# A change to a kernel

A Trainium2 kernel in Tile for eight cores. Each change is traced through the code before it is run; then its result is given, and at the end why.

## The inputs

From the reference program:

~~~python
kernel_name = 'mk_xattn_ffn_d1_seqx_r4_e438a9'
~~~

The reference program's inputs, by name, type and shape, before any split over the cores:

~~~text
x: bfloat16 [8, 512, 256]
ctx_1024: bfloat16 [8, 512, 256]
L0_xattn_Wq: bfloat16 [256, 256]
L0_xattn_bq: bfloat16 [256]
L0_xattn_Wk: bfloat16 [256, 256]
L0_xattn_bk: bfloat16 [256]
L0_xattn_Wv: bfloat16 [256, 256]
L0_xattn_bv: bfloat16 [256]
L0_xattn_gamma: bfloat16 [256]
L0_xattn_beta: bfloat16 [256]
L0_ffn_gate_w: bfloat16 [8, 256]
L0_ffn_expert_w: bfloat16 [8, 256, 256]
~~~

## The kernel

This version passes the check below.

~~~python
from concourse import mybir
BF = mybir.dt.bfloat16
F32 = mybir.dt.float32
I32 = mybir.dt.int32
ALU = mybir.AluOpType
AF = mybir.ActivationFunctionType
ET = mybir.EngineType
def input_shard_spec():
    sp = (("core_a", "core_b", "hbm"), None, None)
    return {"x": sp, "ctx_1024": sp}
def kernel(tc, ins, outs):
    nc = tc.nc
    with (
        tc.sbuf_pool(name="const", bufs=1) as cp,
        tc.sbuf_pool(name="work", bufs=2) as wp,
        tc.sbuf_pool(name="ptile", bufs=4) as pp,
        tc.psum_pool(name="spsum", bufs=2) as sp,
        tc.psum_pool(name="apsum", bufs=1) as ap_,
        tc.psum_pool(name="mpsum", bufs=3) as mp,
        tc.manual_schedule(engines={ET.Pool}),
    ):
        _body(tc, nc, ins, outs[0], cp, wp, pp, sp, ap_, mp)
def _body(tc, nc, ins, out, cp, wp, pp, sp, ap_, mp):
    x, ctx = ins["x"], ins["ctx_1024"]
    x_sb = cp.tile([128, 4, 256], BF, name="x_sb")
    ctxT = cp.tile([128, 2, 512], BF, name="ctxT")
    wk = cp.tile([128, 2, 256], BF, name="wk")
    wq = cp.tile([128, 2, 256], BF, name="wq")
    wkT = cp.tile([128, 2, 256], BF, name="wkT")
    wqT = cp.tile([128, 2, 256], BF, name="wqT")
    wvT = cp.tile([128, 2, 256], BF, name="wvT")
    weT = cp.tile([128, 2, 2048], BF, name="weT")
    rows = cp.tile([1, 3, 256], BF, name="rows")
    gb = cp.tile([128, 2, 256], BF, name="gb")
    gw = cp.tile([8, 256], BF, name="gw")
    xr = x[0].rearrange("(c p) f -> p c f", p=128)
    nc.sync.dma_start(out=x_sb[:, 0, :], in_=xr[:, 0, :])
    nc.scalar.dma_start(out=wk[:], in_=ins["L0_xattn_Wk"][:, :].rearrange("(b p) i -> p b i", p=128))
    nc.sync.dma_start_transpose(out=ctxT[:], in_=ctx[0])
    nc.scalar.dma_start(out=wq[:], in_=ins["L0_xattn_Wq"][:, :].rearrange("(b p) i -> p b i", p=128))
    nc.scalar.dma_start(out=x_sb[:, 1:4, :], in_=xr[:, 1:4, :])
    nc.sync.dma_start_transpose(out=wvT[:], in_=ins["L0_xattn_Wv"][:, :])
    nc.sync.dma_start_transpose(out=weT[:], in_=ins["L0_ffn_expert_w"][:, :, :].rearrange("e f h -> (e f) h"))
    onesm = cp.tile([128, 128], BF, name="onesm")
    ident = cp.tile([128, 128], BF, name="ident")
    negI = cp.tile([128, 128], BF, name="negI")
    mhalf = cp.tile([128, 1], F32, name="mhalf")
    iota8 = cp.tile([128, 8], F32, name="iota8")
    iotai = cp.tile([128, 9], I32, name="iotai")
    pbit = cp.tile([128, 1], I32, name="pbit")
    mask = cp.tile([128, 2], F32, name="mask")
    V = cp.tile([128, 4, 16, 32], BF, name="V")
    nc.vector.memset(onesm[:], 1.0)
    nc.gpsimd.affine_select(out=ident[:], in_=onesm[:], compare_op=ALU.is_equal, fill=0.0, base=0, pattern=[[-1, 128]], channel_multiplier=1)
    for i, n in enumerate(("L0_xattn_bk", "L0_xattn_bq", "L0_xattn_bv")):
        nc.gpsimd.dma_start(out=rows[:, i, :], in_=ins[n][:].unsqueeze(0))
    nc.gpsimd.iota(iotai[:, 0:8], [[1, 8]], base=0, channel_multiplier=0)
    nc.gpsimd.iota(iotai[:, 8:9], [[0, 1]], base=0, channel_multiplier=1)
    nc.vector.memset(mhalf[:], -0.5)
    nc.vector.tensor_scalar(out=pbit[:], in0=iotai[:, 8:9], scalar1=16, scalar2=None, op0=ALU.bitwise_and)
    nc.vector.tensor_scalar(out=mask[:, 1:2], in0=pbit[:], scalar1=1.0 / 16.0, scalar2=None, op0=ALU.mult)
    nc.vector.tensor_scalar(out=mask[:, 0:1], in0=pbit[:], scalar1=-1.0 / 16.0, scalar2=1.0, op0=ALU.mult, op1=ALU.add)
    nc.gpsimd.memset(V[:], 0.0)
    nc.gpsimd.memset(V[:, :, :, 16:17], 1.0)
    nc.gpsimd.dma_start(out=gw[:], in_=ins["L0_ffn_gate_w"][:, :])
    nc.gpsimd.dma_start(out=gb[:, 0, :], in_=ins["L0_xattn_gamma"][:].unsqueeze(0).to_broadcast([128, 256]))
    nc.gpsimd.dma_start(out=gb[:, 1, :], in_=ins["L0_xattn_beta"][:].unsqueeze(0).to_broadcast([128, 256]))
    xb = cp.tile([128, 4, 256], BF, name="xb")
    for c in range(4):
        nc.gpsimd.tensor_tensor(out=xb[:, c, :], in0=x_sb[:, c, :], in1=gb[:, 1, :], op=ALU.add)
    st1 = cp.tile([128, 4, 6], F32, name="st1")
    mv1 = cp.tile([128, 4, 2], F32, name="mv1")
    rs1 = cp.tile([128, 4], F32, name="rs1")
    xn = cp.tile([128, 4, 256], BF, name="xn")
    epsb = cp.tile([128, 1], F32, name="epsb")
    nc.vector.memset(epsb[:], 1e-5)
    nc.scalar.activation(out=mask[:, 0:1], in_=mask[:, 0:1], func=AF.Identity) if False else None
    def ln1(cs):
        lo, hi = cs[0], cs[-1] + 1
        for c in cs:
            nc.vector.bn_stats(st1[:, c, :], x_sb[:, c, :])
            nc.vector.bn_aggr(mv1[:, c, :], st1[:, c, :])
        nc.scalar.activation(out=rs1[:, lo:hi], in_=mv1[:, lo:hi, 1], func=AF.Ln, bias=epsb[:], scale=1.0)
        nc.scalar.activation(out=rs1[:, lo:hi], in_=rs1[:, lo:hi], func=AF.Exp, scale=-0.5)
        for c in cs:
            nc.vector.tensor_scalar(out=xn[:, c, :], in0=x_sb[:, c, :], scalar1=mv1[:, c, 0:1], scalar2=rs1[:, c : c + 1], op0=ALU.subtract, op1=ALU.mult)
    KT = cp.tile([128, 2, 512], BF, name="KT")
    QT = cp.tile([128, 2, 2, 512], BF, name="QT")
    xnT = cp.tile([128, 2, 512], BF, name="xnT")
    biasc = cp.tile([128, 4], F32, name="biasc")
    bqm = cp.tile([128, 2, 2], F32, name="bqm")
    gT = cp.tile([128, 2, 8], BF, name="gT")
    def wtr(dst, src, eng):
        ps = mp.tile([128, 2, 2, 128], BF, name="mT", tag="m")
        for kb in range(2):
            for b in range(2):
                nc.tensor.transpose(ps[:, kb, b, :], src[:, b, kb * 128 : (kb + 1) * 128], ident[:])
        if eng == "act":
            nc.scalar.activation(out=dst[:], in_=ps[:].rearrange("p k b o -> p k (b o)"), func=AF.Copy)
        else:
            nc.vector.tensor_copy(dst[:], ps[:].rearrange("p k b o -> p k (b o)"))
    def biases():
        bps = mp.tile([128, 512], F32, name="m")
        for i in range(2):
            for b in range(2):
                j = 2 * i + b
                nc.tensor.matmul(bps[:, j : j + 1], lhsT=rows[:, i, b * 128 : (b + 1) * 128], rhs=onesm[0:1, 0:1], start=True, stop=True, skip_group_check=True)
        nc.vector.tensor_copy(biasc[:], bps[:, 0:4])
        for b in range(2):
            nc.vector.tensor_scalar(out=bqm[:, b, :], in0=mask[:], scalar1=biasc[:, 2 + b : 3 + b], scalar2=None, op0=ALU.mult)
    def gates():
        gps = mp.tile([128, 512], F32, name="m")
        for b in range(2):
            nc.tensor.matmul(gps[:, b * 8 : b * 8 + 8], lhsT=gw[:, b * 128 : (b + 1) * 128], rhs=ident[0:8, 0:8], start=True, stop=True, skip_group_check=True)
        nc.vector.tensor_copy(gT[:], gps[:, 0:16].rearrange("p (b e) -> p b e", b=2))
        nc.vector.tensor_scalar(out=negI[:], in0=ident[:], scalar1=-1.0 / 256.0, scalar2=None, op0=ALU.mult)
    def kproj(b, k0, kn, eng):
        ps = mp.tile([128, 512], F32, name="m")
        for kb in range(2):
            nc.tensor.matmul(ps[:, 0:kn], lhsT=wkT[:, kb, b * 128 : (b + 1) * 128], rhs=ctxT[:, kb, k0 : k0 + kn], start=kb == 0, stop=kb == 1)
        if eng == "act":
            nc.scalar.activation(out=KT[:, b, k0 : k0 + kn], in_=ps[:, 0:kn], func=AF.Identity, bias=biasc[:, b : b + 1], scale=1.0)
        else:
            nc.vector.tensor_scalar(out=KT[:, b, k0 : k0 + kn], in0=ps[:, 0:kn], scalar1=biasc[:, b : b + 1], scalar2=None, op0=ALU.add)
    def xtr(cs):
        n = len(cs)
        ps = mp.tile([128, 2, 512], BF, name="mT2", tag="m")
        for i, c in enumerate(cs):
            for kb in range(2):
                nc.tensor.transpose(ps[:, kb, i * 128 : (i + 1) * 128], xn[:, c, kb * 128 : (kb + 1) * 128], ident[:])
        nc.vector.tensor_copy(xnT[:, :, cs[0] * 128 : (cs[-1] + 1) * 128], ps[:, :, 0 : n * 128])
    def qproj(b, q0, qn, eng0):
        ps = mp.tile([128, 512], F32, name="m")
        for kb in range(2):
            nc.tensor.matmul(ps[:, 0:qn], lhsT=wqT[:, kb, b * 128 : (b + 1) * 128], rhs=xnT[:, kb, q0 : q0 + qn], start=kb == 0, stop=kb == 1)
        for par in range(2):
            if eng0 == "act" and par == 0:
                nc.scalar.activation(out=QT[:, b, par, q0 : q0 + qn], in_=ps[:, 0:qn], func=AF.Identity, bias=bqm[:, b, par : par + 1], scale=mask[:, par : par + 1])
            else:
                nc.vector.tensor_scalar(out=QT[:, b, par, q0 : q0 + qn], in0=ps[:, 0:qn], scalar1=mask[:, par : par + 1], scalar2=bqm[:, b, par : par + 1], op0=ALU.mult, op1=ALU.add)
    def vproj(kc):
        ps = mp.tile([128, 512], F32, name="m")
        for kb in range(2):
            nc.tensor.matmul(ps[:, 0:256], lhsT=ctxT[:, kb, kc * 128 : (kc + 1) * 128], rhs=wvT[:, kb, :], start=kb == 0, stop=False)
        nc.tensor.matmul(ps[:, 0:256], lhsT=onesm[0:1, :], rhs=rows[:, 2, :], start=False, stop=True)
        nc.vector.tensor_copy(V[:, kc, :, 0:16], ps[:, 0:256].rearrange("p (h d) -> p h d", h=16))
    def qk_exp(c, kcs, q0, qn):
        b = c // 2
        S = sp.tile([128, 2, len(kcs), 2, qn], F32, name="S")
        for kk, kc in enumerate(kcs):
            for par in range(2):
                for gi in range(2):
                    g = 2 * (c % 2) + gi
                    nc.tensor.matmul(
                        S[:, gi, kk, par, :],
                        lhsT=KT[32 * g : 32 * g + 32, b, kc * 128 : (kc + 1) * 128],
                        rhs=QT[32 * g : 32 * g + 32, b, par, q0 : q0 + qn],
                        start=True, stop=True, skip_group_check=True,
                        tile_position=(32 * g, 0),
                    )
        P = pp.tile([128, 2, len(kcs), 2, qn], BF, name="P")
        nc.scalar.activation(out=P[:], in_=S[:], func=AF.Exp)
        return P
    def pv(acc, P, c, kcs, q0, qn):
        for kk, kc in enumerate(kcs):
            for hl in range(4):
                gi, par = hl // 2, hl % 2
                nc.tensor.matmul(acc[32 * hl : 32 * hl + 32, q0 : q0 + qn], lhsT=V[:, kc, 4 * c + hl, :], rhs=P[:, gi, kk, par, :], start=kc == 0, stop=kc == 3, tile_position=(0, 32 * hl), skip_group_check=True)
    def post(c, acc):
        zt = wp.tile([128, 16, 32], F32, name="zt")
        nc.vector.transpose(zt[:], acc[:].rearrange("p (r q) -> p q r", q=16))
        rec = wp.tile([128, 16], F32, name="rec")
        nc.vector.reciprocal(rec[:], zt[:, :, 16])
        z = wp.tile([128, 16, 16], BF, name="z")
        nc.vector.tensor_tensor(out=z[:], in0=zt[:, :, 0:16], in1=rec[:].unsqueeze(2).to_broadcast([128, 16, 16]), op=ALU.mult)
        y = wp.tile([128, 256], BF, name="y")
        nc.vector.tensor_tensor(out=y[:], in0=z[:].rearrange("p h d -> p (h d)"), in1=xn[:, c, :], op=ALU.add)
        s1 = wp.tile([128, 6], F32, name="s1")
        m1 = wp.tile([128, 2], F32, name="m1")
        r1 = wp.tile([128, 1], F32, name="r1")
        nc.vector.bn_stats(s1[:], y[:])
        nc.vector.bn_aggr(m1[:], s1[:])
        nc.vector.tensor_scalar_add(r1[:], m1[:, 1:2], 1e-5)
        nc.gpsimd.tensor_tensor(out=r1[:], in0=r1[:], in1=mhalf[:], op=ALU.pow)
        t = wp.tile([128, 256], F32, name="t")
        nc.vector.scalar_tensor_tensor(out=t[:], in0=y[:], scalar=m1[:, 0:1], in1=gb[:, 0, :], op0=ALU.subtract, op1=ALU.mult)
        x2 = wp.tile([128, 256], BF, name="x2")
        sm = wp.tile([128, 1], BF, name="sm")
        with nc.allow_low_precision(reason="row sum feeds a bf16 matmul operand"):
            nc.vector.scalar_tensor_tensor(out=x2[:], in0=t[:], scalar=r1[:], in1=xb[:, c, :], op0=ALU.mult, op1=ALU.add, accum_out=sm[:])
        ps = mp.tile([128, 512], F32, name="m")
        for kb in range(2):
            sl = ps[:, kb * 128 : (kb + 1) * 128]
            nc.tensor.matmul(sl, lhsT=x2[:, kb * 128 : (kb + 1) * 128], rhs=ident[:], start=True, stop=False, skip_group_check=True)
            nc.tensor.matmul(sl, lhsT=sm[:].to_broadcast([128, 128]), rhs=negI[:], start=False, stop=True, skip_group_check=True)
        x2T = wp.tile([128, 2, 128], BF, name="x2T")
        nc.vector.tensor_copy(x2T[:], ps[:, 0:256].rearrange("p (k q) -> p k q", k=2))
        gps = mp.tile([128, 512], F32, name="m")
        for kb in range(2):
            nc.tensor.matmul(gps[:, 0:8], lhsT=x2T[:, kb, :], rhs=gT[:, kb, :], start=kb == 0, stop=kb == 1)
        sc = wp.tile([128, 8], F32, name="sc")
        mx = wp.tile([128, 8], F32, name="mx")
        ix = wp.tile([128, 8], mybir.dt.uint32, name="ix")
        oh = wp.tile([128, 8], F32, name="oh")
        nc.vector.tensor_copy(sc[:], gps[:, 0:8])
        nc.vector.max(mx[:], sc[:])
        nc.vector.max_index(ix[:], mx[:], sc[:])
        nc.vector.tensor_scalar(out=oh[:], in0=iota8[:], scalar1=ix[:, 0:1], scalar2=None, op0=ALU.is_equal)
        s2 = wp.tile([128, 6], F32, name="s2")
        m2 = wp.tile([128, 2], F32, name="m2")
        r2 = wp.tile([128, 1], F32, name="r2")
        nc.vector.bn_stats(s2[:], x2[:])
        nc.vector.bn_aggr(m2[:], s2[:])
        nc.vector.tensor_scalar_add(r2[:], m2[:, 1:2], 1e-5)
        nc.gpsimd.tensor_tensor(out=r2[:], in0=r2[:], in1=mhalf[:], op=ALU.pow)
        sel = mp.tile([128, 512], F32, name="m")
        nc.tensor.matmul(sel[:, 0:256], lhsT=ident[:], rhs=x2[:], start=True, stop=False)
        for n in range(4):
            eps_ = mp.tile([128, 512], F32, name="m")
            for kb in range(2):
                nc.tensor.matmul(eps_[:], lhsT=x2T[:, kb, :], rhs=weT[:, kb, n * 512 : (n + 1) * 512], start=kb == 0, stop=kb == 1)
            tmp = wp.tile([128, 2, 256], BF, name="tmp")
            nc.vector.tensor_tensor(out=tmp[:], in0=eps_[:].rearrange("p (e f) -> p e f", e=2), in1=oh[:, 2 * n : 2 * n + 2].unsqueeze(2).to_broadcast([128, 2, 256]), op=ALU.mult)
            for i in range(2):
                nc.tensor.matmul(sel[:, 0:256], lhsT=ident[:], rhs=tmp[:, i, :], start=False, stop=(n == 3 and i == 1))
        mr = wp.tile([128, 1], F32, name="mr")
        xq = wp.tile([128, 256], BF, name="xq")
        nc.vector.tensor_tensor(out=mr[:], in0=m2[:, 0:1], in1=r2[:], op=ALU.mult)
        nc.vector.tensor_scalar(out=xq[:], in0=x2[:], scalar1=mr[:], scalar2=None, op0=ALU.subtract)
        o = wp.tile([128, 256], BF, name="o")
        nc.vector.scalar_tensor_tensor(out=o[:], in0=sel[:, 0:256], scalar=r2[:], in1=xq[:], op0=ALU.mult, op1=ALU.add)
        every = wp.tile([128, 8, 256], BF, name="every")
        with tc.collective(replica_groups=[list(range(8))], shared_outs=[every[:]], sems=1) as cc:
            (recv,) = cc.sems
            cc.remote_dma_broadcast_einops(every[:], o[:], remote_sem=recv, repeat="R p f -> S p R f")
            cc.wait_inc(recv, 16, acquire=[every[:]])
        nc.sync.dma_start(out=out[:, c * 128 : (c + 1) * 128, :].rearrange("r p f -> p r f"), in_=every[:])
    wtr(wkT, wk, "act")
    biases()
    ln1([0])
    wtr(wqT, wq, "act")
    kproj(0, 0, 256, "act")
    xtr([0])
    qproj(0, 0, 128, "act")
    ln1([1, 2, 3])
    tiles = [(0, (2 * kp, 2 * kp + 1), qq * 128, 128) for qq in range(4) for kp in range(2)]
    tiles += [(c, (kc,), qh * 256, 256) for c in range(1, 4) for qh in range(2) for kc in range(4)]
    accs = {}
    pend = []
    def drain_pv():
        P, (c, kcs, q0, qn) = pend.pop(0)
        if c not in accs:
            accs[c] = ap_.tile([128, 512], F32, name="acc")
        pv(accs[c], P, c, kcs, q0, qn)
        if kcs[-1] == 3 and q0 + qn == 512:
            post(c, accs[c])
    for n, (c, kcs, q0, qn) in enumerate(tiles):
        if n == 1:
            pass
        P = qk_exp(c, kcs, q0, qn)
        if n == 0:
            kproj(0, 256, 256, "dve")
            xtr([1, 2, 3])
            qproj(0, 128, 384, "dve")
            for kc in range(4):
                vproj(kc)
        if n == 3:
            iota8f = nc.vector.tensor_copy(iota8[:], iotai[:, 0:8])
            gates()
            kproj(1, 0, 512, "dve")
            qproj(1, 0, 512, "dve")
        pend.append((P, (c, kcs, q0, qn)))
        if len(pend) > 1:
            drain_pv()
    drain_pv()
~~~

## The check

Each version is built for the chip and then run in the instruction-level simulator with its race detector on. The run must end, and the outputs must be finite and agree with the reference within bounds. A version can fail by a data race, a semaphore race, a deadlock, NaN or inf, wrong values, a read of memory that it has not written, or a refusal by the build. The simulator fills memory that was never written with NaN and refuses most reads of bytes that still belong to an earlier tile. Tile gives a tile its slot at its first write; tiles of one tag take their slots in the order in which the code first writes them, while other ready work may be reordered; a deadlock over slots is found when the kernel is built. The race detector takes semaphore waits and drains, with what follows from them, as order. Queue order serves between TensorE's matmuls and transposes, except in the row-tile case below; on another engine it does not order a compute instruction's write after an earlier compute instruction's read, whatever the distance. It also counts as data races, when nothing orders them, two engines on one PSUM bank and 32-partition quadrant, reads included; two matmuls from different row tiles of one tiling mode into one bank and quadrant; and two Pool instructions in which different Q7 cores both read or both write the same 16 partitions, the cores being counted from each operand's start partition. A wait on an engine's compute instruction covers its earlier compute instructions. Most reads of SBUF or PSUM bytes last written under another tensor's name are refused, padding included.

## Change 1, to the kernel above

~~~diff
--- before.py
+++ after.py
@@ -2,9 +2,9 @@
 BF = mybir.dt.bfloat16
 F32 = mybir.dt.float32
 I32 = mybir.dt.int32
+U32 = mybir.dt.uint32
 ALU = mybir.AluOpType
 AF = mybir.ActivationFunctionType
-ET = mybir.EngineType
 def input_shard_spec():
     sp = (("core_a", "core_b", "hbm"), None, None)
     return {"x": sp, "ctx_1024": sp}
@@ -13,19 +13,18 @@
     with (
         tc.sbuf_pool(name="const", bufs=1) as cp,
         tc.sbuf_pool(name="work", bufs=2) as wp,
-        tc.sbuf_pool(name="ptile", bufs=4) as pp,
+        tc.sbuf_pool(name="ptile", bufs=8) as pp,
         tc.psum_pool(name="spsum", bufs=2) as sp,
         tc.psum_pool(name="apsum", bufs=1) as ap_,
-        tc.psum_pool(name="mpsum", bufs=3) as mp,
-        tc.manual_schedule(engines={ET.Pool}),
+        tc.psum_pool(name="xpsum", bufs=1) as xp,
+        tc.psum_pool(name="mpsum", bufs=2) as mp,
+        tc.manual_schedule(),
     ):
-        _body(tc, nc, ins, outs[0], cp, wp, pp, sp, ap_, mp)
-def _body(tc, nc, ins, out, cp, wp, pp, sp, ap_, mp):
+        _body(tc, nc, ins, outs[0], cp, wp, pp, sp, ap_, xp, mp)
+def _body(tc, nc, ins, out, cp, wp, pp, sp, ap_, xp, mp):
     x, ctx = ins["x"], ins["ctx_1024"]
     x_sb = cp.tile([128, 4, 256], BF, name="x_sb")
     ctxT = cp.tile([128, 2, 512], BF, name="ctxT")
-    wk = cp.tile([128, 2, 256], BF, name="wk")
-    wq = cp.tile([128, 2, 256], BF, name="wq")
     wkT = cp.tile([128, 2, 256], BF, name="wkT")
     wqT = cp.tile([128, 2, 256], BF, name="wqT")
     wvT = cp.tile([128, 2, 256], BF, name="wvT")
@@ -34,156 +33,169 @@
     gb = cp.tile([128, 2, 256], BF, name="gb")
     gw = cp.tile([8, 256], BF, name="gw")
     xr = x[0].rearrange("(c p) f -> p c f", p=128)
-    nc.sync.dma_start(out=x_sb[:, 0, :], in_=xr[:, 0, :])
-    nc.scalar.dma_start(out=wk[:], in_=ins["L0_xattn_Wk"][:, :].rearrange("(b p) i -> p b i", p=128))
+    nc.scalar.dma_start(out=x_sb[:, 0, :], in_=xr[:, 0, :])
     nc.sync.dma_start_transpose(out=ctxT[:], in_=ctx[0])
-    nc.scalar.dma_start(out=wq[:], in_=ins["L0_xattn_Wq"][:, :].rearrange("(b p) i -> p b i", p=128))
+    nc.scalar.dma_start_transpose(out=wkT[:], in_=ins["L0_xattn_Wk"][:, :])
+    nc.scalar.dma_start_transpose(out=wqT[:], in_=ins["L0_xattn_Wq"][:, :])
     nc.scalar.dma_start(out=x_sb[:, 1:4, :], in_=xr[:, 1:4, :])
     nc.sync.dma_start_transpose(out=wvT[:], in_=ins["L0_xattn_Wv"][:, :])
     nc.sync.dma_start_transpose(out=weT[:], in_=ins["L0_ffn_expert_w"][:, :, :].rearrange("e f h -> (e f) h"))
-    onesm = cp.tile([128, 128], BF, name="onesm")
+    onesm = cp.tile([128, 512], BF, name="onesm")
     ident = cp.tile([128, 128], BF, name="ident")
     negI = cp.tile([128, 128], BF, name="negI")
-    mhalf = cp.tile([128, 1], F32, name="mhalf")
     iota8 = cp.tile([128, 8], F32, name="iota8")
     iotai = cp.tile([128, 9], I32, name="iotai")
     pbit = cp.tile([128, 1], I32, name="pbit")
     mask = cp.tile([128, 2], F32, name="mask")
     V = cp.tile([128, 4, 16, 32], BF, name="V")
-    nc.vector.memset(onesm[:], 1.0)
-    nc.gpsimd.affine_select(out=ident[:], in_=onesm[:], compare_op=ALU.is_equal, fill=0.0, base=0, pattern=[[-1, 128]], channel_multiplier=1)
-    for i, n in enumerate(("L0_xattn_bk", "L0_xattn_bq", "L0_xattn_bv")):
-        nc.gpsimd.dma_start(out=rows[:, i, :], in_=ins[n][:].unsqueeze(0))
-    nc.gpsimd.iota(iotai[:, 0:8], [[1, 8]], base=0, channel_multiplier=0)
-    nc.gpsimd.iota(iotai[:, 8:9], [[0, 1]], base=0, channel_multiplier=1)
-    nc.vector.memset(mhalf[:], -0.5)
-    nc.vector.tensor_scalar(out=pbit[:], in0=iotai[:, 8:9], scalar1=16, scalar2=None, op0=ALU.bitwise_and)
-    nc.vector.tensor_scalar(out=mask[:, 1:2], in0=pbit[:], scalar1=1.0 / 16.0, scalar2=None, op0=ALU.mult)
-    nc.vector.tensor_scalar(out=mask[:, 0:1], in0=pbit[:], scalar1=-1.0 / 16.0, scalar2=1.0, op0=ALU.mult, op1=ALU.add)
-    nc.gpsimd.memset(V[:], 0.0)
-    nc.gpsimd.memset(V[:, :, :, 16:17], 1.0)
-    nc.gpsimd.dma_start(out=gw[:], in_=ins["L0_ffn_gate_w"][:, :])
-    nc.gpsimd.dma_start(out=gb[:, 0, :], in_=ins["L0_xattn_gamma"][:].unsqueeze(0).to_broadcast([128, 256]))
-    nc.gpsimd.dma_start(out=gb[:, 1, :], in_=ins["L0_xattn_beta"][:].unsqueeze(0).to_broadcast([128, 256]))
     xb = cp.tile([128, 4, 256], BF, name="xb")
-    for c in range(4):
-        nc.gpsimd.tensor_tensor(out=xb[:, c, :], in0=x_sb[:, c, :], in1=gb[:, 1, :], op=ALU.add)
     st1 = cp.tile([128, 4, 6], F32, name="st1")
     mv1 = cp.tile([128, 4, 2], F32, name="mv1")
     rs1 = cp.tile([128, 4], F32, name="rs1")
     xn = cp.tile([128, 4, 256], BF, name="xn")
-    epsb = cp.tile([128, 1], F32, name="epsb")
-    nc.vector.memset(epsb[:], 1e-5)
-    nc.scalar.activation(out=mask[:, 0:1], in_=mask[:, 0:1], func=AF.Identity) if False else None
-    def ln1(cs):
-        lo, hi = cs[0], cs[-1] + 1
-        for c in cs:
-            nc.vector.bn_stats(st1[:, c, :], x_sb[:, c, :])
-            nc.vector.bn_aggr(mv1[:, c, :], st1[:, c, :])
-        nc.scalar.activation(out=rs1[:, lo:hi], in_=mv1[:, lo:hi, 1], func=AF.Ln, bias=epsb[:], scale=1.0)
-        nc.scalar.activation(out=rs1[:, lo:hi], in_=rs1[:, lo:hi], func=AF.Exp, scale=-0.5)
-        for c in cs:
-            nc.vector.tensor_scalar(out=xn[:, c, :], in0=x_sb[:, c, :], scalar1=mv1[:, c, 0:1], scalar2=rs1[:, c : c + 1], op0=ALU.subtract, op1=ALU.mult)
     KT = cp.tile([128, 2, 512], BF, name="KT")
     QT = cp.tile([128, 2, 2, 512], BF, name="QT")
     xnT = cp.tile([128, 2, 512], BF, name="xnT")
-    biasc = cp.tile([128, 4], F32, name="biasc")
-    bqm = cp.tile([128, 2, 2], F32, name="bqm")
     gT = cp.tile([128, 2, 8], BF, name="gT")
-    def wtr(dst, src, eng):
-        ps = mp.tile([128, 2, 2, 128], BF, name="mT", tag="m")
-        for kb in range(2):
-            for b in range(2):
-                nc.tensor.transpose(ps[:, kb, b, :], src[:, b, kb * 128 : (kb + 1) * 128], ident[:])
-        if eng == "act":
-            nc.scalar.activation(out=dst[:], in_=ps[:].rearrange("p k b o -> p k (b o)"), func=AF.Copy)
-        else:
-            nc.vector.tensor_copy(dst[:], ps[:].rearrange("p k b o -> p k (b o)"))
-    def biases():
-        bps = mp.tile([128, 512], F32, name="m")
-        for i in range(2):
-            for b in range(2):
-                j = 2 * i + b
-                nc.tensor.matmul(bps[:, j : j + 1], lhsT=rows[:, i, b * 128 : (b + 1) * 128], rhs=onesm[0:1, 0:1], start=True, stop=True, skip_group_check=True)
-        nc.vector.tensor_copy(biasc[:], bps[:, 0:4])
-        for b in range(2):
-            nc.vector.tensor_scalar(out=bqm[:, b, :], in0=mask[:], scalar1=biasc[:, 2 + b : 3 + b], scalar2=None, op0=ALU.mult)
+    warm = cp.tile([1, 1], F32, name="warm")
+    mhalf = cp.tile([128, 4], F32, name="mhalf")
+    nc.vector.memset(onesm[:], 1.0)
+    nc.vector.memset(mhalf[:], -0.5)
+    nc.scalar.activation(out=warm[:], in_=onesm[0:1, 0:1], func=AF.Exp)
+    for i, n in enumerate(("L0_xattn_bk", "L0_xattn_bq")):
+        nc.gpsimd.dma_start(out=rows[:, i, :], in_=ins[n][:].unsqueeze(0))
+    nc.gpsimd.affine_select(out=ident[:], in_=onesm[:, 0:128], compare_op=ALU.is_equal, fill=0.0, base=0, pattern=[[-1, 128]], channel_multiplier=1)
+    nc.gpsimd.iota(iotai[:, 8:9], [[0, 1]], base=0, channel_multiplier=1)
+    nc.gpsimd.iota(iotai[:, 0:8], [[1, 8]], base=0, channel_multiplier=0)
+    nc.vector.memset(V[:].rearrange("p a b c -> p (a b c)").bitcast(U32), 0)
+    nc.vector.memset(V[:, :, :, 16:17], 1.0)
+    nc.vector.tensor_scalar(out=pbit[:], in0=iotai[:, 8:9], scalar1=16, scalar2=None, op0=ALU.bitwise_and)
+    nc.vector.tensor_copy(iota8[:], iotai[:, 0:8])
+    nc.vector.tensor_scalar(out=mask[:, 1:2], in0=pbit[:], scalar1=1.0 / 16.0, scalar2=None, op0=ALU.mult)
+    nc.vector.tensor_scalar(out=mask[:, 0:1], in0=pbit[:], scalar1=-1.0 / 16.0, scalar2=1.0, op0=ALU.mult, op1=ALU.add)
+    nc.vector.tensor_scalar(out=negI[:], in0=ident[:], scalar1=-1.0 / 256.0, scalar2=None, op0=ALU.mult)
+    def rstd(dst, var):
+        nc.vector.tensor_scalar_add(dst, var, 1e-5)
+        nc.gpsimd.tensor_tensor(out=dst, in0=dst, in1=mhalf[:, 0 : dst.shape[1]], op=ALU.pow)
+    def ln1a(cs):
+        for c in cs:
+            nc.vector.bn_stats(st1[:, c, :], x_sb[:, c, :])
+        for c in cs:
+            nc.vector.bn_aggr(mv1[:, c, :], st1[:, c, :])
+        lo, hi = cs[0], cs[-1] + 1
+        rstd(rs1[:, lo:hi], mv1[:, lo:hi, 1])
+    def ln1b(c):
+        nc.vector.tensor_scalar(out=xn[:, c, :], in0=x_sb[:, c, :], scalar1=mv1[:, c, 0:1], scalar2=rs1[:, c : c + 1], op0=ALU.subtract, op1=ALU.mult)
+    def dummy(k, n=512):
+        ps = sp.tile([128, 1024], F32, name="S")
+        for _ in range(k):
+            nc.tensor.matmul(ps[:, 0:n], lhsT=onesm[:, 0:128], rhs=onesm[:, 0:n], start=True, stop=True, skip_group_check=True)
     def gates():
         gps = mp.tile([128, 512], F32, name="m")
         for b in range(2):
             nc.tensor.matmul(gps[:, b * 8 : b * 8 + 8], lhsT=gw[:, b * 128 : (b + 1) * 128], rhs=ident[0:8, 0:8], start=True, stop=True, skip_group_check=True)
         nc.vector.tensor_copy(gT[:], gps[:, 0:16].rearrange("p (b e) -> p b e", b=2))
-        nc.vector.tensor_scalar(out=negI[:], in0=ident[:], scalar1=-1.0 / 256.0, scalar2=None, op0=ALU.mult)
-    def kproj(b, k0, kn, eng):
-        ps = mp.tile([128, 512], F32, name="m")
-        for kb in range(2):
-            nc.tensor.matmul(ps[:, 0:kn], lhsT=wkT[:, kb, b * 128 : (b + 1) * 128], rhs=ctxT[:, kb, k0 : k0 + kn], start=kb == 0, stop=kb == 1)
+    def proj_bias(ps, i, b, n):
+        nc.tensor.matmul(ps[:, 0:n], lhsT=rows[:, i, b * 128 : (b + 1) * 128], rhs=onesm[0:1, 0:n], start=True, stop=False)
+    def kproj(ps, b, k0, kn, eng):
+        for kb in range(2):
+            nc.tensor.matmul(ps[:, 0:kn], lhsT=wkT[:, kb, b * 128 : (b + 1) * 128], rhs=ctxT[:, kb, k0 : k0 + kn], start=False, stop=kb == 1)
         if eng == "act":
-            nc.scalar.activation(out=KT[:, b, k0 : k0 + kn], in_=ps[:, 0:kn], func=AF.Identity, bias=biasc[:, b : b + 1], scale=1.0)
+            nc.scalar.activation(out=KT[:, b, k0 : k0 + kn], in_=ps[:, 0:kn], func=AF.Copy)
         else:
-            nc.vector.tensor_scalar(out=KT[:, b, k0 : k0 + kn], in0=ps[:, 0:kn], scalar1=biasc[:, b : b + 1], scalar2=None, op0=ALU.add)
-    def xtr(cs):
-        n = len(cs)
-        ps = mp.tile([128, 2, 512], BF, name="mT2", tag="m")
-        for i, c in enumerate(cs):
-            for kb in range(2):
-                nc.tensor.transpose(ps[:, kb, i * 128 : (i + 1) * 128], xn[:, c, kb * 128 : (kb + 1) * 128], ident[:])
-        nc.vector.tensor_copy(xnT[:, :, cs[0] * 128 : (cs[-1] + 1) * 128], ps[:, :, 0 : n * 128])
-    def qproj(b, q0, qn, eng0):
-        ps = mp.tile([128, 512], F32, name="m")
-        for kb in range(2):
-            nc.tensor.matmul(ps[:, 0:qn], lhsT=wqT[:, kb, b * 128 : (b + 1) * 128], rhs=xnT[:, kb, q0 : q0 + qn], start=kb == 0, stop=kb == 1)
+            nc.vector.tensor_copy(KT[:, b, k0 : k0 + kn], ps[:, 0:kn])
+    def xtr(pool, c):
+        ps = pool.tile([128, 2, 128], BF, name="mT2", tag="m" if pool is mp else "x")
+        for kb in range(2):
+            nc.tensor.transpose(ps[:, kb, :], xn[:, c, kb * 128 : (kb + 1) * 128], ident[:])
+        nc.vector.tensor_copy(xnT[:, :, c * 128 : (c + 1) * 128], ps[:])
+    def qproj(ps, b, q0, qn, eng="dve"):
+        for kb in range(2):
+            nc.tensor.matmul(ps[:, 0:qn], lhsT=wqT[:, kb, b * 128 : (b + 1) * 128], rhs=xnT[:, kb, q0 : q0 + qn], start=False, stop=kb == 1)
         for par in range(2):
-            if eng0 == "act" and par == 0:
-                nc.scalar.activation(out=QT[:, b, par, q0 : q0 + qn], in_=ps[:, 0:qn], func=AF.Identity, bias=bqm[:, b, par : par + 1], scale=mask[:, par : par + 1])
+            if eng == "both" and par == 0:
+                nc.scalar.activation(out=QT[:, b, par, q0 : q0 + qn], in_=ps[:, 0:qn], func=AF.Copy, scale=mask[:, par : par + 1])
             else:
-                nc.vector.tensor_scalar(out=QT[:, b, par, q0 : q0 + qn], in0=ps[:, 0:qn], scalar1=mask[:, par : par + 1], scalar2=bqm[:, b, par : par + 1], op0=ALU.mult, op1=ALU.add)
+                nc.vector.tensor_scalar(out=QT[:, b, par, q0 : q0 + qn], in0=ps[:, 0:qn], scalar1=mask[:, par : par + 1], scalar2=None, op0=ALU.mult)
     def vproj(kc):
         ps = mp.tile([128, 512], F32, name="m")
         for kb in range(2):
             nc.tensor.matmul(ps[:, 0:256], lhsT=ctxT[:, kb, kc * 128 : (kc + 1) * 128], rhs=wvT[:, kb, :], start=kb == 0, stop=False)
-        nc.tensor.matmul(ps[:, 0:256], lhsT=onesm[0:1, :], rhs=rows[:, 2, :], start=False, stop=True)
+        nc.tensor.matmul(ps[:, 0:256], lhsT=onesm[0:1, 0:128], rhs=rows[:, 2, :], start=False, stop=True)
         nc.vector.tensor_copy(V[:, kc, :, 0:16], ps[:, 0:256].rearrange("p (h d) -> p h d", h=16))
-    def qk_exp(c, kcs, q0, qn):
+    tiles = [(0, (2 * kp, 2 * kp + 1), qq) for qq in range(4) for kp in range(2)]
+    tiles += [(c, (kc,), qh) for c in range(1, 4) for qh in range(2) for kc in range(4)]
+    def rhs_cols(t, src):
+        c, kcs, qq = t
+        if c == 0:
+            return src[:, qq * 128 : (qq + 1) * 128]
+        return src.rearrange("p (r q) -> p q r", q=16)[:, 8 * qq : 8 * qq + 8, :]
+    def qk(t):
+        c, kcs, qq = t
         b = c // 2
-        S = sp.tile([128, 2, len(kcs), 2, qn], F32, name="S")
+        S = sp.tile([128, 1024], F32, name="S")
+        w = 512 // len(kcs) // 2
         for kk, kc in enumerate(kcs):
             for par in range(2):
                 for gi in range(2):
                     g = 2 * (c % 2) + gi
+                    o = gi * 512 + (kk * 2 + par) * w
+                    dst = S[:, o : o + w]
+                    if c:
+                        dst = dst.rearrange("p (q r) -> p q r", r=32)
                     nc.tensor.matmul(
-                        S[:, gi, kk, par, :],
+                        dst,
                         lhsT=KT[32 * g : 32 * g + 32, b, kc * 128 : (kc + 1) * 128],
-                        rhs=QT[32 * g : 32 * g + 32, b, par, q0 : q0 + qn],
+                        rhs=rhs_cols(t, QT[32 * g : 32 * g + 32, b, par, :]),
                         start=True, stop=True, skip_group_check=True,
                         tile_position=(32 * g, 0),
                     )
-        P = pp.tile([128, 2, len(kcs), 2, qn], BF, name="P")
+        return S
+    def ex(S):
+        P = pp.tile([128, 1024], BF, name="P")
         nc.scalar.activation(out=P[:], in_=S[:], func=AF.Exp)
         return P
-    def pv(acc, P, c, kcs, q0, qn):
+    def pv(acc, P, t):
+        c, kcs, qq = t
+        w = 512 // len(kcs) // 2
         for kk, kc in enumerate(kcs):
             for hl in range(4):
                 gi, par = hl // 2, hl % 2
-                nc.tensor.matmul(acc[32 * hl : 32 * hl + 32, q0 : q0 + qn], lhsT=V[:, kc, 4 * c + hl, :], rhs=P[:, gi, kk, par, :], start=kc == 0, stop=kc == 3, tile_position=(0, 32 * hl), skip_group_check=True)
-    def post(c, acc):
-        zt = wp.tile([128, 16, 32], F32, name="zt")
-        nc.vector.transpose(zt[:], acc[:].rearrange("p (r q) -> p q r", q=16))
-        rec = wp.tile([128, 16], F32, name="rec")
-        nc.vector.reciprocal(rec[:], zt[:, :, 16])
-        z = wp.tile([128, 16, 16], BF, name="z")
-        nc.vector.tensor_tensor(out=z[:], in0=zt[:, :, 0:16], in1=rec[:].unsqueeze(2).to_broadcast([128, 16, 16]), op=ALU.mult)
-        y = wp.tile([128, 256], BF, name="y")
-        nc.vector.tensor_tensor(out=y[:], in0=z[:].rearrange("p h d -> p (h d)"), in1=xn[:, c, :], op=ALU.add)
-        s1 = wp.tile([128, 6], F32, name="s1")
+                o = gi * 512 + (kk * 2 + par) * w
+                nc.tensor.matmul(acc[32 * hl : 32 * hl + 32, qq * w : (qq + 1) * w], lhsT=V[:, kc, 4 * c + hl, :], rhs=P[:, o : o + w], start=kc == 0, stop=kc == 3, tile_position=(0, 32 * hl), skip_group_check=True)
+    ctxs = {}
+    def zpart(c, acc, h):
+        if c not in ctxs:
+            ctxs[c] = dict(
+                zt=wp.tile([128, 16, 32], F32, name="zt"),
+                rec=wp.tile([128, 16], F32, name="rec"),
+                y=wp.tile([128, 256], BF, name="y"),
+                s1=wp.tile([128, 12], F32, name="s1"),
+            )
+        d = ctxs[c]
+        zt, rec, y, s1 = d["zt"], d["rec"], d["y"], d["s1"]
+        q = slice(8 * h, 8 * h + 8)
+        f = slice(128 * h, 128 * h + 128)
+        if c == 0:
+            if h == 0:
+                nc.vector.transpose(zt[:], acc[:].rearrange("p (r q) -> p q r", q=16))
+        else:
+            nc.vector.transpose(zt[:, q, :], acc[:, 256 * h : 256 * h + 256].rearrange("p (q r) -> p q r", r=32))
+        nc.vector.reciprocal(rec[:, q], zt[:, q, 16])
+        nc.vector.tensor_tensor(out=zt[:, q, 0:16], in0=zt[:, q, 0:16], in1=rec[:, q].unsqueeze(2).to_broadcast([128, 8, 16]), op=ALU.mult)
+        nc.vector.tensor_tensor(out=y[:, f].rearrange("p (q d) -> p q d", d=16), in0=zt[:, q, 0:16], in1=xn[:, c, f].rearrange("p (q d) -> p q d", d=16), op=ALU.add)
+        nc.vector.bn_stats(s1[:, 6 * h : 6 * h + 6], y[:, f])
+    def post(c):
+        last = c == 3
+        d = ctxs[c]
+        y, s1 = d["y"], d["s1"]
         m1 = wp.tile([128, 2], F32, name="m1")
         r1 = wp.tile([128, 1], F32, name="r1")
-        nc.vector.bn_stats(s1[:], y[:])
         nc.vector.bn_aggr(m1[:], s1[:])
-        nc.vector.tensor_scalar_add(r1[:], m1[:, 1:2], 1e-5)
-        nc.gpsimd.tensor_tensor(out=r1[:], in0=r1[:], in1=mhalf[:], op=ALU.pow)
+        rstd(r1[:], m1[:, 1:2])
         t = wp.tile([128, 256], F32, name="t")
         nc.vector.scalar_tensor_tensor(out=t[:], in0=y[:], scalar=m1[:, 0:1], in1=gb[:, 0, :], op0=ALU.subtract, op1=ALU.mult)
+        yield
         x2 = wp.tile([128, 256], BF, name="x2")
         sm = wp.tile([128, 1], BF, name="sm")
         with nc.allow_low_precision(reason="row sum feeds a bf16 matmul operand"):
@@ -193,40 +205,64 @@
             sl = ps[:, kb * 128 : (kb + 1) * 128]
             nc.tensor.matmul(sl, lhsT=x2[:, kb * 128 : (kb + 1) * 128], rhs=ident[:], start=True, stop=False, skip_group_check=True)
             nc.tensor.matmul(sl, lhsT=sm[:].to_broadcast([128, 128]), rhs=negI[:], start=False, stop=True, skip_group_check=True)
+        if not last:
+            yield
         x2T = wp.tile([128, 2, 128], BF, name="x2T")
         nc.vector.tensor_copy(x2T[:], ps[:, 0:256].rearrange("p (k q) -> p k q", k=2))
         gps = mp.tile([128, 512], F32, name="m")
         for kb in range(2):
             nc.tensor.matmul(gps[:, 0:8], lhsT=x2T[:, kb, :], rhs=gT[:, kb, :], start=kb == 0, stop=kb == 1)
+        s2 = wp.tile([128, 6], F32, name="s2")
+        m2 = wp.tile([128, 2], F32, name="m2")
+        r2 = wp.tile([128, 1], F32, name="r2")
+        nc.vector.bn_stats(s2[:], x2[:])
+        nc.vector.bn_aggr(m2[:], s2[:])
+        rstd(r2[:], m2[:, 1:2])
+        if not last:
+            yield
         sc = wp.tile([128, 8], F32, name="sc")
         mx = wp.tile([128, 8], F32, name="mx")
-        ix = wp.tile([128, 8], mybir.dt.uint32, name="ix")
+        ix = wp.tile([128, 8], U32, name="ix")
         oh = wp.tile([128, 8], F32, name="oh")
         nc.vector.tensor_copy(sc[:], gps[:, 0:8])
         nc.vector.max(mx[:], sc[:])
         nc.vector.max_index(ix[:], mx[:], sc[:])
         nc.vector.tensor_scalar(out=oh[:], in0=iota8[:], scalar1=ix[:, 0:1], scalar2=None, op0=ALU.is_equal)
-        s2 = wp.tile([128, 6], F32, name="s2")
-        m2 = wp.tile([128, 2], F32, name="m2")
-        r2 = wp.tile([128, 1], F32, name="r2")
-        nc.vector.bn_stats(s2[:], x2[:])
-        nc.vector.bn_aggr(m2[:], s2[:])
-        nc.vector.tensor_scalar_add(r2[:], m2[:, 1:2], 1e-5)
-        nc.gpsimd.tensor_tensor(out=r2[:], in0=r2[:], in1=mhalf[:], op=ALU.pow)
-        sel = mp.tile([128, 512], F32, name="m")
+        sel = xp.tile([128, 512], F32, name="x")
         nc.tensor.matmul(sel[:, 0:256], lhsT=ident[:], rhs=x2[:], start=True, stop=False)
+        accq = []
+        def accumulate(stop):
+            tmp = accq.pop(0)
+            for i in range(2):
+                nc.tensor.matmul(sel[:, 0:256], lhsT=ident[:], rhs=tmp[:, i, :], start=False, stop=stop and i == 1)
         for n in range(4):
-            eps_ = mp.tile([128, 512], F32, name="m")
+            if last:
+                big = sp.tile([128, 1024], F32, name="S") if n % 2 == 0 else big
+                eps_ = big[:, (n % 2) * 512 : (n % 2) * 512 + 512]
+            else:
+                eps_ = mp.tile([128, 512], F32, name="m")[:]
             for kb in range(2):
-                nc.tensor.matmul(eps_[:], lhsT=x2T[:, kb, :], rhs=weT[:, kb, n * 512 : (n + 1) * 512], start=kb == 0, stop=kb == 1)
-            tmp = wp.tile([128, 2, 256], BF, name="tmp")
-            nc.vector.tensor_tensor(out=tmp[:], in0=eps_[:].rearrange("p (e f) -> p e f", e=2), in1=oh[:, 2 * n : 2 * n + 2].unsqueeze(2).to_broadcast([128, 2, 256]), op=ALU.mult)
-            for i in range(2):
-                nc.tensor.matmul(sel[:, 0:256], lhsT=ident[:], rhs=tmp[:, i, :], start=False, stop=(n == 3 and i == 1))
+                nc.tensor.matmul(eps_, lhsT=x2T[:, kb, :], rhs=weT[:, kb, n * 512 : (n + 1) * 512], start=kb == 0, stop=kb == 1)
+            tmp = wp.tile([128, 2, 256], BF, name="tmp%d" % n)
+            if last and n % 2 == 1:
+                for i in range(2):
+                    e = 2 * n + i
+                    nc.scalar.activation(out=tmp[:, i, :], in_=eps_[:, i * 256 : (i + 1) * 256], func=AF.Copy, scale=oh[:, e : e + 1])
+            else:
+                nc.vector.tensor_tensor(out=tmp[:], in0=eps_.rearrange("p (e f) -> p e f", e=2), in1=oh[:, 2 * n : 2 * n + 2].unsqueeze(2).to_broadcast([128, 2, 256]), op=ALU.mult)
+            accq.append(tmp)
+            if not last:
+                if n > 0:
+                    accumulate(False)
+                yield
+        while accq:
+            accumulate(len(accq) == 1)
         mr = wp.tile([128, 1], F32, name="mr")
         xq = wp.tile([128, 256], BF, name="xq")
         nc.vector.tensor_tensor(out=mr[:], in0=m2[:, 0:1], in1=r2[:], op=ALU.mult)
         nc.vector.tensor_scalar(out=xq[:], in0=x2[:], scalar1=mr[:], scalar2=None, op0=ALU.subtract)
+        if not last:
+            yield
         o = wp.tile([128, 256], BF, name="o")
         nc.vector.scalar_tensor_tensor(out=o[:], in0=sel[:, 0:256], scalar=r2[:], in1=xq[:], op0=ALU.mult, op1=ALU.add)
         every = wp.tile([128, 8, 256], BF, name="every")
@@ -235,41 +271,89 @@
             cc.remote_dma_broadcast_einops(every[:], o[:], remote_sem=recv, repeat="R p f -> S p R f")
             cc.wait_inc(recv, 16, acquire=[every[:]])
         nc.sync.dma_start(out=out[:, c * 128 : (c + 1) * 128, :].rearrange("r p f -> p r f"), in_=every[:])
-    wtr(wkT, wk, "act")
-    biases()
-    ln1([0])
-    wtr(wqT, wq, "act")
-    kproj(0, 0, 256, "act")
-    xtr([0])
-    qproj(0, 0, 128, "act")
-    ln1([1, 2, 3])
-    tiles = [(0, (2 * kp, 2 * kp + 1), qq * 128, 128) for qq in range(4) for kp in range(2)]
-    tiles += [(c, (kc,), qh * 256, 256) for c in range(1, 4) for qh in range(2) for kc in range(4)]
+    dummy(8)
+    ln1a([0])
+    kps = mp.tile([128, 512], F32, name="m")
+    proj_bias(kps, 0, 0, 256)
+    qps = mp.tile([128, 512], F32, name="m")
+    proj_bias(qps, 1, 0, 128)
+    ln1b(0)
+    xtr(xp, 0)
+    kproj(kps, 0, 0, 256, "act")
+    qproj(qps, 0, 0, 128, "both")
+    nc.gpsimd.dma_start(out=rows[:, 2, :], in_=ins["L0_xattn_bv"][:].unsqueeze(0))
+    S = [qk(tiles[0])]
+    kps = mp.tile([128, 512], F32, name="m")
+    proj_bias(kps, 0, 0, 256)
+    kproj(kps, 0, 256, 256, "dve")
+    ln1a([1, 2, 3])
+    S.append(qk(tiles[1]))
+    nc.gpsimd.dma_start(out=gb[:, 0, :], in_=ins["L0_xattn_gamma"][:].unsqueeze(0).to_broadcast([128, 256]))
+    nc.gpsimd.dma_start(out=gb[:, 1, :], in_=ins["L0_xattn_beta"][:].unsqueeze(0).to_broadcast([128, 256]))
+    nc.gpsimd.dma_start(out=gw[:], in_=ins["L0_ffn_gate_w"][:, :])
+    def early():
+        for c in range(1, 4):
+            ln1b(c)
+            xtr(xp, c)
+            ps = mp.tile([128, 512], F32, name="m")
+            proj_bias(ps, 1, 0, 128)
+            qproj(ps, 0, c * 128, 128)
+            vproj(c - 1)
+            yield
+        vproj(3)
+        yield
+        for c in range(4):
+            nc.gpsimd.tensor_tensor(out=xb[:, c, :], in0=x_sb[:, c, :], in1=gb[:, 1, :], op=ALU.add)
+        gates()
+        ps = mp.tile([128, 512], F32, name="m")
+        proj_bias(ps, 0, 1, 512)
+        kproj(ps, 1, 0, 512, "dve")
+        yield
+        ps = mp.tile([128, 512], F32, name="m")
+        proj_bias(ps, 1, 1, 512)
+        qproj(ps, 1, 0, 512)
+    fillers = [early()]
+    def step():
+        for g in list(fillers):
+            try:
+                next(g)
+                break
+            except StopIteration:
+                fillers.remove(g)
     accs = {}
     pend = []
     def drain_pv():
-        P, (c, kcs, q0, qn) = pend.pop(0)
+        P, t = pend.pop(0)
+        c, kcs, qq = t
         if c not in accs:
             accs[c] = ap_.tile([128, 512], F32, name="acc")
-        pv(accs[c], P, c, kcs, q0, qn)
-        if kcs[-1] == 3 and q0 + qn == 512:
-            post(c, accs[c])
-    for n, (c, kcs, q0, qn) in enumerate(tiles):
-        if n == 1:
+        pv(accs[c], P, t)
+        if kcs[-1] == 3:
+            if c == 0 and qq == 3:
+                zpart(c, accs[c], 0)
+                zpart(c, accs[c], 1)
+                fillers.append(post(c))
+            elif c > 0:
+                zpart(c, accs[c], qq)
+                if qq == 1:
+                    fillers.append(post(c))
+    N = len(tiles)
+    step()
+    for n in range(N):
+        P = ex(S[n])
+        if n + 2 < N:
+            S.append(qk(tiles[n + 2]))
+        if n >= 5 or n == N - 1:
+            while pend and (len(pend) > 1 or n == N - 1):
+                drain_pv()
+                if n < N - 1 and n > 8:
+                    break
+                if n < N - 1 and len(pend) <= max(1, 8 - n):
+                    break
+        pend.append((P, tiles[n]))
+        step()
+    while pend:
+        drain_pv()
+    for g in fillers:
+        for _ in g:
             pass
-        P = qk_exp(c, kcs, q0, qn)
-        if n == 0:
-            kproj(0, 256, 256, "dve")
-            xtr([1, 2, 3])
-            qproj(0, 128, 384, "dve")
-            for kc in range(4):
-                vproj(kc)
-        if n == 3:
-            iota8f = nc.vector.tensor_copy(iota8[:], iotai[:, 0:8])
-            gates()
-            kproj(1, 0, 512, "dve")
-            qproj(1, 0, 512, "dve")
-        pend.append((P, (c, kcs, q0, qn)))
-        if len(pend) > 1:
-            drain_pv()
-    drain_pv()
~~~

### Trace

1. Hunks in order.
- Header: `U32` added, `ET` dropped. `ptile` goes 4 to 8 bufs, `mpsum` 3 to 2, new `xpsum` with 1. `manual_schedule()` now covers every engine.
- Loads: `wk`/`wq` and their PE transposes are replaced by `dma_start_transpose` on the scalar queue.
- Constants: `onesm` is 512 wide, `mhalf` 4 wide, `V` is zeroed through a U32 view, `warm` is new.
- LN1: ACT Ln/Exp becomes `rstd` on DVE and Pool.
- Projections: biases enter PSUM by a K=1 matmul.
- `qk`/`ex`/`pv`: flat [128,1024] tiles, and a q-major column order for c>0.
- `zpart`/`post`: halves, generators with yields, `sel` in `xp`, `eps_` of the last chunk in `S` slots.
- Driver: `qk` two tiles ahead, delayed `pv`, fillers.

2. PSUM space. `S` is 1024 fp32 = 4 KiB = 2 banks, times 2 = 4. `acc` takes 1, `x` 1, `m` 2: 8 of 8. Is `x` one tag? `xtr` passes `tag="m" if pool is mp else "x"`, and `sel` has `name="x"`. The old pools total 4+1+3 = 8 only if a name serves as the tag (`name="mT", tag="m"` next to `name="m"`), so `x` is one bank. It fits exactly.

3. Transposing DMAs. `wkT` receives W[o, kb*128+p] at [p, kb, o]; the removed `wtr` stored the same `p k (b o)`, and `wvT` already arrived that way. Two queues now transpose (`nc.sync` for ctxT, wvT, weT; `nc.scalar` for wkT, wqT). The Trainium skill's page "DMA: Bandwidth & Descriptors" warns that two transpose streams in flight corrupt each other. Tile serializes these, and in program order the chain ctxT, wkT, wqT, wvT, weT has no cycle.

4. Constants. `V` is 4*16*32 BF = 4096 bytes per partition, a whole number of words. The zero view belongs to the same tensor, so no other name writes it. Column 16 is then 1.0, columns 0:16 come from `vproj`, 17:31 stay zero. `dummy` reads `onesm[:, 0:512]`, all of it set by the memset. `warm` is written and never read. `ident`, `iotai` and `negI` are written before their readers. `ET` has no remaining use.

5. `rstd`. `ln1a([0])` gives dst [128,1], `ln1a([1,2,3])` dst [128,3]; `mhalf[:, 0 : dst.shape[1]]` matches and is set. Pool touches SBUF only, with every operand starting at partition 0, so each Q7 core keeps its own partitions.

6. Bias matmuls. `proj_bias(kps, 0, 0, 256)` has start=True over 128 partitions and 256 columns; `kproj` adds with start=False on the same 256. For q: 128 and 128; for b=1: 512 and 512. Could the interleaved `qps` group or the `xtr` transpose clear the bits of `kps`? They lie in other banks, and a start clears only its own bank. Row position is 0 for both K=1 and K=128, so PE queue order serves. `AF.Copy` with `scale=mask[:, par : par + 1]` is a per-partition scale, which the skill's ScalarE page allows; `mask` times (q + bias) equals the old formula.

7. First trips of the driver, all engines in program order. `dummy` takes S slot 0, `qk(tiles[0])` slot 1, `qk(tiles[1])` slot 0. The latter needs KT 256:512, copied just before by `kproj(kps, 0, 256, 256, "dve")`; that copy waits for PE work after `dummy`, so the overwrite is ordered.
The first `step()` writes QT 128:256 and V[0]. n=0: `ex(S[0])`, then `qk(tiles[2])` (qq=1, QT ready) takes slot 1 behind that exp. The step at n=0 writes QT 256:384 and V[1]; n=1 QT 384:512 and V[2]; n=2 V[3]; n=3 xb, gT and KT b=1; n=4 QT b=1.
tiles[4] (qq=2) is emitted at n=2, tiles[6] (qq=3) at n=4, tiles[8] (c=1) at n=6, tiles[16] (b=1) at n=14. Each comes after its writer. rows[:, 2] is loaded before the first `vproj`; gb and gw before `early`.

8. Delayed `pv`. pend holds 5 at n=5: two drained, 3 left, one appended. n=6 drains 2, 3; n=7 drains 4, 5; n=8 drains 6; n=9 drains 7; after that tile n-2. At most 6 P tiles are live against 8 slots. V is complete at n=4, before the first `pv`.

9. Fillers and slots. A non-last `post` has eight yields, so nine steps. post(0) is appended at n=9 and ends at n=17; post(1) starts in that same step and ends at n=25; post(2) starts there.
Is `y` or `zt` of chunk 2 written before chunk 0 lets go? `zpart(2, ., 0)` runs when tile 19 drains, n=21, four trips after post(0) ended. Chunk 3: tile 27, n=29, after post(1) ended at n=25. With 2 bufs no first write precedes the release it needs.
`sel` has one slot: `o` of post(0) reads it at n=17 before post(1) writes its own. `m`: `ps` is read by `x2T`, `gps` by `sc`, and each `eps_` by its `tmp`, before a third tile. FIFO stepping keeps two posts from interleaving. No slot cycle.

10. Column order for c>0. `rhs_cols` yields [32,8,32], q outer with step 1 and r step 16; dst is `p (q r)` of 256, so column q*32+r holds query r*16+q. `zpart` transposes `acc[:, 256*h : 256*h+256]` as q blocks of 32 r, giving zt[32hl+r, q, d], what the old `p (r q) -> p q r` gave. For c=0 that old form is kept. `qk` and `pv` share `o = gi * 512 + (kk * 2 + par) * w`: w=128 with two kcs, 256 with one, ending at 512 in each bank. gi selects the bank, so the row tiles g differ by bank.

11. acc between halves. DVE reads columns 0:256 while qq=1's `pv` wants columns 256:512 of the same bank and quadrants. Is that a collision? Both are accesses of one tensor, and Tile serializes same-bank pairs of different engines within a tensor. The start at qq=1 clears the bits of half 0 after its kc=3, so no sum is lost. The next chunk's `acc` waits for the transposes, issued before it.

12. `post` detail. s1 [128,12] holds two six-value groups of 128 elements each; `bn_aggr` combines equal counts. `accumulate(len(accq) == 1)` is evaluated before the pop, so stop lands on the last tmp, and tmp0 to tmp3 each enter once. In the last chunk `big` covers n=0,1 then n=2,3 in two S slots, free after the final exps, one bank per n. ACT multiplies experts 2, 3, 6, 7 by `oh[:, e : e + 1]`, DVE the rest: all eight.

13. End. n=31 drains 29 and 30 and appends 31; the tail drains 31, appends post(3), exhausts post(2), then post(3). Each core sends before it waits in its collective, in the same chunk order on all eight, so none waits on a later send.

14. Weighing. No fault was found. The riskiest new access is the half-acc transpose beside the next half's `pv`, closed by Tile's same-bank ordering within `accs[c]` and by kc=3 preceding the read. Next is full manual order, closed by the slot trace of steps 7 to 9. What remains is builder acceptance of the new forms (the bitcast memset, the grouped `bn_aggr`). The forecast is a pass.

Verdict before the run: it passes the check (chance of passing: 82 in 100).

### Result

The version passed the check.

## Why change 1 passed

A near version read memory that it had not written, or went out of bounds:

~~~text
concourse.bass_interp.WorkerFailure: Worker process crashed during simulation: 1 (exit code 1), 2 (exit code 1), 3 (exit code 1), 4 (exit code 1), 5 (exit code 1), 6 (exit code 1), 7 (exit code 1), 8 (exit code 1)
Worker 1 raised RuntimeError: Attempt to read data for sbuf tensor QT_147 (id: 29) accessed memory that's uninitialized
(The other workers' errors are in this exception's `raised`, and on stderr.)
~~~

From that version to this one:

~~~diff
--- before.py
+++ after.py
@@ -339,4 +339,5 @@
                     fillers.append(post(c))
     N = len(tiles)
+    step()
     for n in range(N):
         P = ex(S[n])
~~~

The break was easiest where `qk` runs two tiles ahead of `ex`. With n=0 the loop emits `S.append(qk(tiles[n + 2]))`, that is tiles[2] = (0, (0, 1), 1). Its matmuls read QT, b=0, both parities, columns 128:256. Only the first resumption of `early()` writes those: `ln1b(1)`, `xtr(xp, 1)`, then `qproj(ps, 0, c * 128, 128)` with c=1. The bare `step()` before `for n in range(N):` puts that writer ahead.

The in-loop `step()` stands at the end of a trip, after the look-ahead `qk`. The near version lacks only the extra call, so at n=0 the read comes first in program order. Its message, a read of uninitialized `QT_147`, fits: before the loop `qproj(qps, 0, 0, 128, "both")` had filled only columns 0:128. The message prints no columns or instruction; by recount tiles[2] is the only tile there that reads QT ahead of its writer, since tiles[3] and tiles[4] would still follow their writers by one trip and tiles[6] by two.

The rule is from the check and the message: bytes that a matmul reads, as `qk` reads QT here, must be written before their first read in program order. With the call, QT 128:256, 256:384 and 384:512 are written before the loop, at n=0 and at n=1, and first read at n=0, n=2 and n=4.

On a chip. No chip run of this version is shown, and a pass in the simulator leaves that open.

The trace in hindsight. The forecast was right. Step 7 decided it: it places the first `step()` before the loop and pairs the first look-ahead tile that needs each new QT or KT piece with its writer. Step 14 ranked the half-`acc` transpose as riskiest, though the near version broke at step 7's place. One slip: step 8, "V is complete at n=4"; `vproj(3)` runs in n=2's step, as step 7 itself has it, and the first `pv` is at n=5. The other counts hold on recount: two drains at n=5, six P tiles at most, nine steps per non-last `post`, ends at n=17 and n=25. Step 2's name-as-tag inference and step 14's open doubts over the bitcast memset and grouped `bn_aggr` are settled by the pass.

To carry over. When a loop issues reads several tiles ahead while a generator writes their operands piecewise, tabulate for each tile the trip of its first read against the step that writes its columns, beginning with the first look-ahead.
